# A change to a kernel

A Trainium2 kernel in raw Bass. Each change is traced through the code before it is run; then its result is given, and at the end why.

## The inputs

From the reference program:

~~~python
kernel_name = 'mk_adj_resnorm_d2_adj_r2_35a902'
_drawn_inputs = setup_inputs
def setup_inputs(seed: int=0):
    np.random.seed(seed)
    _w = jnp.asarray
    def _rec_inputs():
        import jax
        import jax.numpy as jnp
        _gk = jax.random.key(seed)
        x = 7.22e-05 + 1 * jax.random.normal(jax.random.fold_in(_gk, 1), (4096, 256), jnp.float32)
        _w = (1.0 + jnp.arange(4096, dtype=jnp.float32)) ** (-0.5)
        _w = _w / _w.mean()
        _pij = jnp.clip(0.00390625 * _w[:, None] * _w[None, :], 0.0, 1.0)
        _a = jax.random.uniform(jax.random.fold_in(_gk, 2), (4096, 4096)) < _pij
        _a = jnp.logical_or(_a, jnp.eye(4096, dtype=bool))
        _af = _a.astype(jnp.float32)
        _af = _af * jax.random.uniform(jax.random.fold_in(_gk, 3), (4096, 4096), jnp.float32, 0.05, 1)
        adj = _af
        return (x, adj)
    x, adj = _rec_inputs()
    def _L0_gnn_setup():
        import jax, jax.numpy as jnp
        import numpy as np
        N = 8192
        F_IN = 256
        F_OUT = 256
        key = jax.random.key(seed)
        k = jax.random.split(key, 6)
        h = jax.random.normal(k[0], (N, F_IN), dtype=jnp.float32)
        adj = jax.random.uniform(k[1], (N, N), dtype=jnp.float32)
        W_neigh = jax.random.normal(k[2], (F_OUT, F_IN), dtype=jnp.float32) * (1.0 / np.sqrt(F_IN))
        b_neigh = jax.random.normal(k[3], (F_OUT,), dtype=jnp.float32) * 0.01
        W_self = jax.random.normal(k[4], (F_OUT, F_IN), dtype=jnp.float32) * (1.0 / np.sqrt(F_IN))
        b_self = jax.random.normal(k[5], (F_OUT,), dtype=jnp.float32) * 0.01
        return {'h': h, 'adj': adj, 'W_neigh': W_neigh, 'b_neigh': b_neigh, 'W_self': W_self, 'b_self': b_self}
    _L0_gnn_all = _L0_gnn_setup()
    _L0_gnn_in = {k: v for k, v in _L0_gnn_all.items() if k in ('W_neigh', 'b_neigh', 'W_self', 'b_self')}
    del _L0_gnn_all
    def _L1_gnn_setup():
        import jax, jax.numpy as jnp
        import numpy as np
        N = 4096
        DIN = 256
        DOUT = 256
        key = jax.random.key(seed)
        k1, k2, k3 = jax.random.split(key, 3)
        x = jax.random.normal(k1, (N, DIN), dtype=jnp.float32)
        adj = jax.random.uniform(k2, (N, N), dtype=jnp.float32)
        W = jax.random.normal(k3, (DIN, DOUT), dtype=jnp.float32) * (1.0 / np.sqrt(DIN))
        b = jnp.zeros((DOUT,), dtype=jnp.float32)
        return {'x': x, 'adj': adj, 'W': W, 'b': b}
    _L1_gnn_all = _L1_gnn_setup()
    _L1_gnn_in = {k: v for k, v in _L1_gnn_all.items() if k in ('W', 'b')}
    del _L1_gnn_all
    return {'x': x, 'adj': adj, 'L0_gnn_W_neigh': _L0_gnn_in['W_neigh'], 'L0_gnn_b_neigh': _L0_gnn_in['b_neigh'], 'L0_gnn_W_self': _L0_gnn_in['W_self'], 'L0_gnn_b_self': _L0_gnn_in['b_self'], 'L1_gnn_W': _L1_gnn_in['W'], 'L1_gnn_b': _L1_gnn_in['b']}
def setup_inputs(seed=0):
    import zlib
    import numpy as np
    out = dict(_drawn_inputs(seed))
    spreads = {'L1_gnn_b': (0.0, 0.1)}
    factors = {'L0_gnn_b_neigh': 8.0, 'L0_gnn_b_self': 8.0}
    for name, (base, spread) in spreads.items():
        noise = np.random.default_rng([zlib.crc32(name.encode()), seed]).standard_normal(out[name].shape)
        drawn = base * np.exp(spread * noise) if base else spread * noise
        out[name] = jnp.asarray(drawn.astype(out[name].dtype))
    for name, factor in factors.items():
        out[name] = (out[name] * factor).astype(out[name].dtype)
    return out
~~~

## The kernel

This version passes the check below. Lines that stand in the diff are not repeated here, as marked.

~~~python
import numpy as np
import concourse.bass as bass
from concourse import mybir
from contextlib import ExitStack
N = 4096
F = 256
P = 128
FH = F // P
JT = N // P
IB = 512
NB = N // IB
TB = IB // P
UJ = 2
NU = JT // UJ
UW = UJ * IB
RING = 4
# ... lines 17 to 22 stand in the diff
def build(nc, x_nat, xt_in, adj_in, wn_in, bn_in, ws_in, bs_in, w1_in, b1_in, out):
    f32 = mybir.dt.float32
    f32r = mybir.dt.float32r
    ALU = mybir.AluOpType
    ACT = mybir.ActivationFunctionType
    ctx = ExitStack()
    with ctx:
        def sb(name, shape, dt=f32):
            return ctx.enter_context(nc.sbuf_tensor(name, shape, dt))
        def sem(name):
            return ctx.enter_context(nc.semaphore(name))
        x1_dram = nc.dram_tensor("x1_scratch", [NB, TB, P, F], f32, kind="Internal").ap()
        xs = sb("xs", [P, JT, 2, F], f32r)
        zs = sb("zs", [P, ZOWN, 2, F], f32r)
        raw = sb("raw", [P, RING, UW])
        hi = sb("hi", [P, RING, UW], f32r)
        lo = sb("lo", [P, RING, UW], f32r)
        acc = sb("acc", [P, 2, UW])
        st_hi = sb("st_hi", [P, FH, IB], f32r)
        st_lo = sb("st_lo", [P, FH, IB], f32r)
        xt = sb("xt_sb", [P, FH, IB])
        wn = sb("wn_sb", [P, 2, FH, F], f32r)
        ws = sb("ws_sb", [P, 2, FH, F], f32r)
        w1_hi, w1_lo = xs[:, TB], xs[:, TB + 1]
        res = sb("res", [P, TB, F])
        tt = sb("tt", [P, TB, F])
        bias0 = sb("bias0", [P, F])
        bias1 = sb("bias1", [P, F])
        bias_s = sb("bias_s", [P, F])
        ones = sb("ones", [P, 1])
        marks = sb("marks", [P, 3])
        root_in = sb("root_in", [P, 2 * TB])
        root = sb("root", [P, 2 * TB])
        inv_root = sb("inv_root", [P, 2 * TB])
        newton = sb("newton", [P, 2 * TB])
        rstd = inv_root[:, 0:TB]
        pos = sb("pos", [P, TB])
        rdeg = sb("rdeg", [P, TB])
        d_all = sb("d_all", [P, JT])
        d_cur = sb("d_cur", [P, TB])
        stats = sb("stats", [P, TB, 6])
        mv = sb("mv", [P, TB, 2])
        sums = sb("sums", [P, TB])
        nmean = sb("nmean", [P, TB])
        squares = sb("squares", [P, TB])
        nmr = sb("nmr", [P, TB])
# ... lines 69 to 75 stand in the diff
        tt_stored = sem("tt_stored")
        ones_set = sem("ones_set")
        xh_ready, xl_ready = sem("xh_ready"), sem("xl_ready")
        wh_ready, wl_ready = sem("wh_ready"), sem("wl_ready")
        xth_ready, xtl_ready = sem("xth_ready"), sem("xtl_ready")
        h_ready, l_ready, acc_done = sem("h_ready"), sem("l_ready"), sem("acc_done")
        acc_folded = sem("acc_folded")
        unit_done = sem("unit_done")
        sth_ready, stl_ready = sem("sth_ready"), sem("stl_ready")
        rs_summed, rs_copied = sem("rs_summed"), sem("rs_copied")
        tile_done, tile_read = sem("tile_done"), sem("tile_read")
        root_ready, root_taken = sem("root_ready"), sem("root_taken")
        mean_ready, squares_ready = sem("mean_ready"), sem("squares_ready")
        norm_ready = sem("norm_ready")
        x1_ready, zh_ready, z_ready = sem("x1_ready"), sem("zh_ready"), sem("z_ready")
        half_done, y_ready = sem("half_done"), sem("y_ready")
        dve_chain = sem("dve_chain")
        block = ctx.enter_context(nc.Block())
        def slot(u):
            return u % RING
        def is_last(e):
            return isinstance(e, int) and e == NB - 1
# ... lines 98 to 104 stand in the diff
            return (res, tt)[c % 2][:, :, :]
        def z_tile(t, e):
# ... lines 107 to 112 stand in the diff
            return (w1_lo if part else w1_hi)[:, k, :]
        def stationary(layer, part, jt, f):
            if layer == 0:
                return xs[:, jt, part, f * P:(f + 1) * P]
            src = zs[:, jt] if jt < ZOWN else xs[:, jt - ZOWN]
            return src[:, part, f * P:(f + 1) * P]
        def layers(eng, one_block, last_epilogue):
            for layer in range(2):
                one_block(layer, 0, 0, None if layer == 0 else (0, NB - 1))
                with eng.Fori(1, NB - 1, 2) as b:
                    one_block(layer, b, 1, (layer, b - 1))
                    one_block(layer, b + 1, 0, (layer, b))
                one_block(layer, NB - 1, 1, (layer, NB - 2))
            last_epilogue((1, NB - 1))
        @block.sync
# ... lines 128 to 146 stand in the diff
                sp.dma_start(xt[:, :, :], xt_in[b]).then_inc(xt_full, 16)
            def load_residual(layer, e):
                if layer == 1:
                    sp.wait_ge(tt_stored, (NB + 1) * 16)
                rows = x_nat[e] if layer == 0 else x1_dram[e].rearrange("t p f -> p t f")
                sp.dma_start(res[:, :, :], rows).then_inc(res_full, 16)
            def one_block(layer, b, parity, epi):
# ... lines 154 to 160 stand in the diff
                        else:
                            sp.wait_ge(l_ready, g0 + (u - RING + 1))
                        if layer == 0 or (is_first(b) and u < RING):
                            sp.wait_ge(acc_done, g0 + (u - RING + 1))
                    sp.dma_start(raw[:, slot(u), :], adj_in[b, u]).then_inc(raw_full[slot(u)], 16)
# ... lines 166 to 186 stand in the diff
        def _(pool):
            pool.memset(ones[:, :], 1.0).then_inc(ones_set, 1)
            pool.memset(marks[:, 0:1], 0.0).then_inc(tt_stored, 16)
        @block.scalar
        def _(act):
            def split_hi(dst, src):
                return act.activation(dst, src, ACT.Copy)
            def prologue(b, v):
                if v == xt_unit(b):
                    act.wait_ge(xt_full, (b + 1) * 16)
                    if not is_first(b):
                        act.wait_ge(tile_done, b * TB)
                    split_hi(st_hi[:, :, :], xt[:, :, :]).then_inc(xth_ready, 1)
            def before_unit(n, parity, v):
                if v == 3:
                    act.wait_ge(unit_done, (n + 1) * NU)
                    split_hi(st_hi[:, :, :], ps_main[parity][:, :, :]).then_inc(sth_ready, 1)
            def square_tiles(n, pair):
                act.wait_ge(mean_ready, n * 2 + (pair + 1))
                for t in (2 * pair, 2 * pair + 1):
                    act.activation(ps_epi[:, t, 0:F], tt[:, t, :], ACT.Square, bias=nmean[:, t:t + 1],
                                   accum_out=squares[:, t:t + 1]).then_inc(squares_ready, 1)
            def norm_tile(n, t):
                if t == 0:
                    act.wait_ge(norm_ready, n + 1)
                act.activation(tt[:, t, :], tt[:, t, :], ACT.Identity, bias=nmr[:, t:t + 1],
                               scale=rstd[:, t:t + 1]).then_inc(x1_ready, 1)
            def z_hi(n, e, t):
                act.wait_ge(x1_ready, n * TB + (t + 1))
                act.activation(z_tile(t, e)[:, 0, 0, :], tt[:, t, :], ACT.Copy,
                               scale=d_cur[:, t:t + 1]).then_inc(zh_ready, 1)
            def after_unit(layer, e, v):
                n = e + layer * NB
                if v in (8, 10):
                    square_tiles(n, v // 2 - 4)
                if v == 11:
                    act.wait_ge(root_ready, n + 1)
                    m = 2 * TB if layer == 0 else TB
                    act.activation(root[:, 0:m], root_in[:, 0:m], ACT.Sqrt).then_inc(root_taken, 1)
                if v == 13:
                    norm_tile(n, 0)
                    norm_tile(n, 1)
                    if layer == 0:
                        z_hi(n, e, 0)
                if v == 14:
                    norm_tile(n, 2)
                    norm_tile(n, 3)
                    if layer == 0:
                        z_hi(n, e, 1)
                if v == 15:
                    if layer == 0:
                        z_hi(n, e, 2)
                        z_hi(n, e, 3)
                    act.wait_ge(x1_ready, (n + 1) * TB)
                    dst = (x1_dram if layer == 0 else out)[e]
                    act.dma_start(dst.rearrange("t p f -> p t f"), tt[:, :, :]).then_inc(tt_stored, 16)
            def one_block(layer, b, parity, epi):
                g0 = b * NU + layer * NB * NU
# ... lines 245 to 259 stand in the diff
                            split_hi(ws[:, 0], xt[:, :, F:2 * F]).then_inc(wh_ready, 1)
                    else:
                        before_unit(epi[1] + epi[0] * NB, 1 - parity, u)
                        if layer == 1 and is_first(b) and u == 6:
                            act.wait_ge(w1_full, 16)
                            split_hi(w1_hi, xt[:, :, 0:F]).then_inc(wh_ready, 1)
                    if layer == 0:
                        prologue(b, u)
                    if epi is None and u < WHOLE:
                        continue
                    act.wait_ge(raw_full[slot(u)], (k0 + (u // RING + 1)) * 16)
                    if not (epi is None and u < RING):
                        act.wait_ge(unit_done, g0 + (u - RING + 1))
                    split_hi(hi[:, slot(u), :], raw[:, slot(u), :]).then_inc(h_ready, 1)
# ... lines 274 to 291 stand in the diff
        LINKS = (2 + 2 * TB + 4, 1 + TB + 4)
        @block.vector
        def _(dve):
            links = [0, 0]
            def link(ins):
                links[0] += 1
                return ins.then_inc(dve_chain, 1)
            def linked(but=0):
                dve.wait_ge(dve_chain, links[1] + links[0] - but)
            def split_lo(dst, src, hi_part):
                return dve.tensor_tensor(dst, src, hi_part.bitcast(f32), ALU.subtract)
            def prologue(b, v, p):
                if (v, p) == (xt_unit(b), 1):
                    dve.wait_ge(xth_ready, b + 1)
                    split_lo(st_lo[:, :, :], xt[:, :, :], st_hi[:, :, :]).then_inc(xtl_ready, 1)
            def begin(layer, e):
                links[0], links[1] = 0, e * LINKS[layer] + (NB * LINKS[0] if layer else 0)
            def degrees(e, p):
                sums_of_rows = ps_epi[:, TB - 1, 0:TB]
                if p == 0:
                    dve.wait_ge(rs_summed, e + 1)
                    link(dve.tensor_scalar(rdeg[:, :], sums_of_rows, EPS_DEG, None, ALU.add))
                if p == 1:
                    dve.tensor_scalar(pos[:, :], sums_of_rows, 0.0, None, ALU.is_gt)
                    linked()
                    link(dve.reciprocal(rdeg[:, :], rdeg[:, :]))
                if p == 2:
                    dve.tensor_scalar(root_in[:, TB:2 * TB], sums_of_rows, TINY, None, ALU.max)\
                       .then_inc(rs_copied, 1)
            def scale_product(layer, n, t):
                dve.wait_ge(tile_done, n * TB + (t + 1))
                if t == 0:
                    dve.wait_ge(tt_stored, (n + 1) * 16)
                    linked()
                ins = dve.scalar_tensor_tensor(
                    out=tt[:, t, :], in0=ps_epi[:, t, 0:F], scalar=(rdeg, d_cur)[layer][:, t:t + 1],
                    in1=(bias0, bias1)[layer][:, :], op0=ALU.mult, op1=ALU.add)
                if layer == 0:
                    link(ins)
                else:
                    ins.then_inc(tile_read, 1)
            def add_self(n, t):
                linked()
                dve.tensor_tensor(tt[:, t, :], ps_epi[:, t, F:2 * F], tt[:, t, :], ALU.add)\
                   .then_inc(tile_read, 1)
            def add_residual(n, t):
                if t == 0:
                    dve.wait_ge(res_full, (n + 1) * 16)
                dve.wait_ge(tile_read, n * TB + (t + 1))
                link(dve.scalar_tensor_tensor(out=tt[:, t, :], in0=tt[:, t, :], scalar=0.0, in1=res[:, t, :],
                                              op0=ALU.max, op1=ALU.add, accum_out=sums[:, t:t + 1]))
            def negate_means(pair):
                linked()
                at = slice(2 * pair, 2 * pair + 2)
                dve.tensor_scalar(nmean[:, at], sums[:, at], -1.0 / F, None, ALU.mult).then_inc(mean_ready, 1)
            def root_argument(n):
                dve.wait_ge(squares_ready, (n + 1) * TB)
                dve.tensor_scalar(root_in[:, 0:TB], squares[:, :], 1.0 / F, EPS_NORM, ALU.mult, ALU.add)\
                   .then_inc(root_ready, 1)
            def newton_step(layer, n, step):
                m = 2 * TB if layer == 0 else TB
                r, q, a = inv_root[:, 0:m], newton[:, 0:m], root_in[:, 0:m]
                if step == 0:
                    dve.wait_ge(root_taken, n + 1)
                    link(dve.reciprocal(r, root[:, 0:m]))
                if step == 1:
                    linked()
                    link(dve.scalar_tensor_tensor(out=q, in0=a, scalar=-0.5, in1=r, op0=ALU.mult, op1=ALU.mult))
                if step == 2:
                    linked()
                    link(dve.tensor_tensor(q, q, r, ALU.mult))
                if step == 3:
                    linked()
                    link(dve.scalar_tensor_tensor(out=r, in0=q, scalar=1.5, in1=r, op0=ALU.add, op1=ALU.mult))
            def norm_scales(layer, e):
                linked()
                if layer == 0:
                    r_sum = inv_root[:, TB:2 * TB]
                    dve.tensor_tensor(d_cur[:, :], r_sum, pos[:, :], ALU.mult)
                    dve.tensor_tensor(d_all[:, bass.ds(e * TB, TB)], r_sum, pos[:, :], ALU.mult)
                dve.tensor_tensor(nmr[:, :], nmean[:, :], rstd, ALU.mult).then_inc(norm_ready, 1)
            def z_lo(n, e, t):
                dve.wait_ge(zh_ready, n * TB + (t + 1))
                z = z_tile(t, e)
                dve.scalar_tensor_tensor(out=z[:, 0, 1, :], in0=tt[:, t, :], scalar=d_cur[:, t:t + 1],
                                         in1=z[:, 0, 0, :].bitcast(f32), op0=ALU.mult,
                                         op1=ALU.subtract).then_inc(z_ready, 1)
            def epilogue(layer, e, parity, v, p):
                n = e + layer * NB
                if (v, p) == (0, 0):
                    begin(layer, e)
                if (v, p) == (0, 1) and layer == 0:
                    dve.wait_ge(acc_done, (e + 1) * NU)
                    a = acc[:, parity, :]
                    dve.tensor_tensor(a[:, 0:IB], a[:, 0:IB], a[:, IB:UW], ALU.add).then_inc(acc_folded, 1)
                if (v, p) == (3, 0):
                    dve.wait_ge(sth_ready, n + 1)
                    split_lo(st_lo[:, :, :], ps_main[parity][:, :, :], st_hi[:, :, :]).then_inc(stl_ready, 1)
                if v == 4 and layer == 0:
                    degrees(e, p)
                if (v, p) == (4, 0) and layer == 1:
                    link(dve.tensor_copy(d_cur[:, :], d_all[:, bass.ds(e * TB, TB)]))
                if 5 <= v < 5 + TB:
                    if p == 0:
                        scale_product(layer, n, v - 5)
                    if p == 1 and layer == 0:
                        add_self(n, v - 5)
                    if p == 2:
                        add_residual(n, v - 5)
                if v in (7, 9) and p == 1:
                    negate_means((v - 7) // 2)
                if (v, p) == (11, 0):
                    root_argument(n)
                if (v, p) == (11, 2):
                    newton_step(layer, n, 0)
                if v == 12:
                    newton_step(layer, n, p + 1)
                if (v, p) == (13, 0):
                    norm_scales(layer, e)
                if v == 15 and layer == 0:
                    z_lo(n, e, p)
                    if p == 2:
                        z_lo(n, e, 3)
            def one_block(layer, b, parity, epi):
                g0 = b * NU + layer * NB * NU
                def place(u, p):
                    if epi is not None:
                        epilogue(*epi, 1 - parity, u, p)
                    if layer == 0:
# ... lines 421 to 432 stand in the diff
                        if u == 15:
                            dve.wait_ge(bias_full, 48)
                            dve.tensor_tensor(bias0[:, :], bias0[:, :], bias_s[:, :], ALU.add)
                    elif layer == 1 and is_first(b) and u == 6:
                        dve.wait_ge(wh_ready, 3)
# ... lines 438 to 443 stand in the diff
                        split_lo(lo[:, slot(u), :], raw[:, slot(u), :], hi[:, slot(u), :]).then_inc(l_ready, 1)
                    place(u, 1)
                    if layer == 0:
                        a = acc[:, parity, :]
                        if u == 1:
                            dve.tensor_tensor(a, raw[:, slot(0), :], raw[:, slot(1), :], ALU.add)\
                               .then_inc(acc_done, 2)
                        if u > 1:
                            dve.wait_ge(acc_done, g0 + u)
                            dve.tensor_tensor(a, a, raw[:, slot(u), :], ALU.add).then_inc(acc_done, 1)
                    place(u, 2)
                assert epi is None or links[0] == LINKS[epi[0]], links
            def last_epilogue(epi):
                layer, e = epi
# ... lines 458 to 489 stand in the diff
        def _(pe):
            def product(ps, rows, weight):
                passes = [(st_hi, 0), (st_hi, 1), (st_lo, 0)]
                for k in range(FH):
                    for q, (st, part) in enumerate(passes):
                        last = pe.matmul(ps, st[:, k, rows], weight(part, k),
                                         start=(k == 0 and q == 0), stop=(k == FH - 1 and q == 2))
                return last
            def prologue(b, u):
                t = u - xt_unit(b)
                if 0 <= t < TB:
                    if t == 0:
                        pe.wait_ge(wl_ready, 2)
                        pe.wait_ge(xtl_ready, b + 1)
                    product(ps_epi[:, t, F:2 * F], slice(t * P, (t + 1) * P), lambda part, k: ws[:, part, k, :])
            def epilogue(layer, e, parity, u):
                n = e + layer * NB
                if u == 0 and layer == 0:
                    pe.wait_ge(acc_folded, e + 1)
                    pe.wait_ge(ones_set, 1)
                    for t in range(TB):
                        last = pe.matmul(ps_epi[:, TB - 1, t:t + 1], acc[:, parity, t * P:(t + 1) * P],
                                         ones[:, :], start=True, stop=True)
                    last.then_inc(rs_summed, 1)
                if 1 <= u < 1 + TB:
                    t = u - 1
                    if t == 0:
                        pe.wait_ge(stl_ready, n + 1)
                    if t == TB - 1 and layer == 0:
                        pe.wait_ge(rs_copied, e + 1)
                    product(ps_epi[:, t, 0:F], slice(t * P, (t + 1) * P),
                            lambda part, k: moving_weight(layer, part, k)).then_inc(tile_done, 1)
# ... lines 522 to 571 stand in the diff
    from concourse.bass_utils import run_bass_kernel_spmd
    as_np = np.asarray
    x, adj = as_np(x), as_np(adj)
    def contraction_rows(w):
        return np.ascontiguousarray(w.reshape(FH, P, F).transpose(1, 0, 2))
    arrays = {
        "x_nat": np.ascontiguousarray(x.reshape(NB, TB, P, F).transpose(0, 2, 1, 3)),
        "xt": np.ascontiguousarray(x.T.reshape(FH, P, NB, IB).transpose(2, 1, 0, 3)),
        "adj_t": np.ascontiguousarray(adj.T.reshape(NU, UJ, P, NB, IB).transpose(3, 0, 2, 1, 4))
                   .reshape(NB, NU, P, UW),
        "wn": contraction_rows(as_np(L0_gnn_W_neigh).T),
        "bn": as_np(L0_gnn_b_neigh),
        "ws": contraction_rows(as_np(L0_gnn_W_self).T),
        "bs": as_np(L0_gnn_b_self),
        "w1": contraction_rows(as_np(L1_gnn_W)),
        "b1": as_np(L1_gnn_b),
    }
    nc = bacc.Bacc("TRN2", target_bir_lowering=False, num_devices=1)
    args = [nc.dram_tensor(name, a.shape, mybir.dt.from_np(a.dtype), kind="ExternalInput").ap()
            for name, a in arrays.items()]
    out = nc.dram_tensor("out", (NB, TB, P, F), mybir.dt.float32, kind="ExternalOutput").ap()
    build(nc, *args, out)
    r = run_bass_kernel_spmd(nc, [arrays], core_ids=[0])
    return r.results[0]["out"].reshape(N, F)
~~~

## The check

Each version is built for the chip and then run in the instruction-level simulator with its race detector on. The run must end, and the outputs must be finite and agree with the reference within bounds. A version can fail by a data race, a semaphore race, a deadlock, NaN or inf, wrong values, a read of memory that it has not written, or a refusal by the build. The simulator fills memory that was never written with NaN and refuses most reads of bytes that still belong to an earlier tile. The race detector takes semaphore waits and drains, with what follows from them, as order. Queue order serves between TensorE's matmuls and transposes, except in the row-tile case below; on another engine it does not order a compute instruction's write after an earlier compute instruction's read, whatever the distance. It also counts as data races, when nothing orders them, two engines on one PSUM bank and 32-partition quadrant, reads included; two matmuls from different row tiles of one tiling mode into one bank and quadrant; and two Pool instructions in which different Q7 cores both read or both write the same 16 partitions, the cores being counted from each operand's start partition. A wait on an engine's compute instruction covers its earlier compute instructions. Most reads of SBUF or PSUM bytes last written under another tensor's name are refused, padding included.

## Change 1, to the kernel above

~~~diff
--- before.py
+++ after.py
@@ -17,6 +17,10 @@
 XC = 4
 WHOLE = XC // UJ
 ZOWN = JT - TB
+HB = IB // 2
+HT = TB // 2
+TAIL = NU - RING
+WARM = 7
 EPS_DEG = 1e-5
 EPS_NORM = 1e-5
 TINY = 1e-35
@@ -69,7 +73,10 @@
         ps_main = [ctx.enter_context(nc.psum_tensor(f"ps_main{i}", [P, FH, IB], f32)) for i in range(2)]
         ps_epi = ctx.enter_context(nc.psum_tensor("ps_epi", [P, TB, 2 * F], f32))
         raw_full = [sem(f"raw_full{s}") for s in range(RING)]
-        x_first_full = [sem(f"x_first_full{u}") for u in range(WHOLE)]
+        raw_head = sem("raw_head")
+        x_first_full = [sem(f"x_first_full{i}") for i in range(3)]
+        warm_set = sem("warm_set")
+        part_ready, whole_ready = sem("part_ready"), sem("whole_ready")
         x_full = [sem(f"x_full{s}") for s in range(2)]
         wn_full, ws_full, w1_full, bias_full = sem("wn_full"), sem("ws_full"), sem("w1_full"), sem("bias_full")
         xt_full, res_full = sem("xt_full"), sem("res_full")
@@ -98,7 +105,7 @@
         def is_first(b):
             return isinstance(b, int) and b == 0
         def xt_unit(b):
-            return 10 if is_first(b) else 9
+            return 11 if is_first(b) else 9
         def x_stage(c):
             if c == 0:
                 return acc[:, 1, :].rearrange("p (t f) -> p t f", t=XC)
@@ -107,6 +114,10 @@
             if is_last(e):
                 return xs[:, t:t + 1]
             return zs[:, bass.ds(e * TB + t, 1)]
+        def partial(f):
+            return xt[:, f, 0:HB]
+        def whole(f):
+            return xt[:, f, HB:IB]
         def moving_weight(layer, part, k):
             if layer == 0:
                 return wn[:, part, k, :]
@@ -128,19 +139,17 @@
         def _(sp):
             def load_x(c):
                 if c >= 3:
-                    sp.wait_ge(xl_ready, c - 1)
+                    sp.wait_ge(xl_ready, c - 2)
                 sp.dma_start(x_stage(c), x_nat[c]).then_inc(x_full[c % 2], 16)
-            def load_x_first(half):
-                at = slice(half * UJ, (half + 1) * UJ)
-                sp.dma_start(x_stage(0)[:, at, :], x_nat[0, :, at, :]).then_inc(x_first_full[half], 16)
             def load_weights():
                 sp.dma_start(xt[:, :, 0:F], wn_in).then_inc(wn_full, 16)
                 sp.dma_start(xt[:, :, F:2 * F], ws_in).then_inc(ws_full, 16)
+            def load_biases():
                 for dst, src in ((bias0, bn_in), (bias_s, bs_in), (bias1, b1_in)):
                     sp.dma_start(dst[:, :], src.rearrange("(a n) -> a n", a=1).to_broadcast([P, F]))\
                       .then_inc(bias_full, 16)
             def load_xt(b, u):
-                if u != (8 if is_first(b) else 3):
+                if u != (11 if is_first(b) else 3):
                     return
                 if is_first(b):
                     sp.wait_ge(wl_ready, 2)
@@ -154,7 +163,9 @@
                 g0 = b * NU + layer * NB * NU
                 for u in range(NU):
                     if epi is None and u == 0:
-                        load_x_first(0)
+                        sp.dma_start(raw[:, 0, 0:IB], adj_in[0, 0, :, 0:IB]).then_inc(raw_head, 16)
+                        sp.dma_start(raw[:, 0, IB:UW], adj_in[0, 0, :, IB:UW]).then_inc(raw_full[0], 16)
+                        continue
                     if not (epi is None and u < RING):
                         if epi is None and u - RING < WHOLE:
                             sp.wait_ge(unit_done, u - RING + 1)
@@ -166,21 +177,23 @@
                     if layer == 0:
                         load_xt(b, u)
                     if epi is None:
-                        if u == 0:
-                            load_x_first(1)
-                        elif u % 2 == 1 and u < NU - 1:
+                        if u % 2 == 1 and u < NU - 1:
                             load_x((u + 1) // 2)
-                        if u == 4:
+                        if u == 8:
                             load_weights()
+                        if u == 12:
+                            load_biases()
                     elif u == 2:
                         load_residual(*epi)
                         if layer == 1 and is_first(b):
                             sp.dma_start(xt[:, :, 0:F], w1_in).then_inc(w1_full, 16)
             def last_epilogue(epi):
                 load_residual(*epi)
-                for t in range(TB // 2):
-                    sp.wait_ge(y_ready, t + 1)
+                for t in range(HT):
+                    sp.wait_ge(x1_ready, (2 * NB - 1) * TB + t + 1)
                     sp.dma_start(out[NB - 1, t], tt[:, t, :]).then_inc(tt_stored, 16)
+                sp.wait_ge(y_ready, 1)
+                sp.dma_start(out[NB - 1, HT], tt[:, HT, :]).then_inc(tt_stored, 16)
                 sp.wait_ge(tt_stored, (2 * NB + TB) * 16)
             layers(sp, one_block, last_epilogue)
         @block.gpsimd
@@ -245,15 +258,15 @@
                 k0 = b * (NU // RING) + layer * NB * (NU // RING)
                 for u in range(NU):
                     if epi is None:
-                        if u % 2 == 0:
+                        if u % 2 == 0 and u > 0:
                             c = u // 2
-                            if c == 0:
-                                for full in x_first_full:
-                                    act.wait_ge(full, 16)
-                            else:
-                                act.wait_ge(x_full[c % 2], 16 * ((c + 1) // 2))
+                            act.wait_ge(x_full[c % 2], 16 * ((c + 1) // 2))
                             split_hi(xs[:, c * XC:(c + 1) * XC, 0, :], x_stage(c)).then_inc(xh_ready, 1)
-                        if u == 7:
+                        if u == NU - 1:
+                            for full in x_first_full:
+                                act.wait_ge(full, 16)
+                            split_hi(xs[:, 0:XC, 0, :], x_stage(0)).then_inc(xh_ready, 1)
+                        if u == 8:
                             act.wait_ge(wn_full, 16)
                             split_hi(wn[:, 0], xt[:, :, 0:F]).then_inc(wh_ready, 1)
                             act.wait_ge(ws_full, 16)
@@ -274,18 +287,38 @@
                     if epi is not None:
                         after_unit(*epi, u)
             def last_epilogue(epi):
-                for f in range(FH):
+                def stationary_hi(f):
                     act.wait_ge(half_done, f + 1)
-                    split_hi(st_hi[:, f, :], ps_main[1][:, f, :]).then_inc(sth_ready, 1)
-                act.wait_ge(root_ready, 2 * NB)
-                act.activation(root[:, 0:TB], root_in[:, 0:TB], ACT.Sqrt).then_inc(root_taken, 1)
-                act.wait_ge(norm_ready, 2 * NB)
-                for t in range(TB // 2, TB):
+                    split_hi(st_hi[:, f, 0:HB], ps_main[1][:, f, 0:HB]).then_inc(sth_ready, 1)
+                def keep_partial(f):
+                    act.wait_ge(stl_ready, 2 * NB + f)
+                    act.activation(partial(f), ps_main[1][:, f, HB:IB], ACT.Copy).then_inc(part_ready, 1)
+                def stationary_hi_late(f):
+                    act.wait_ge(whole_ready, f + 1)
+                    split_hi(st_hi[:, f, HB:IB], whole(f)).then_inc(sth_ready, 1)
+                def square_root(h):
+                    act.wait_ge(root_ready, 2 * NB + h)
+                    at = slice(h * HT, (h + 1) * HT)
+                    act.activation(root[:, at], root_in[:, at], ACT.Sqrt).then_inc(root_taken, 1)
+                def normalise(h, t):
+                    act.wait_ge(norm_ready, 2 * NB + h)
                     act.activation(tt[:, t, :], tt[:, t, :], ACT.Identity, bias=nmr[:, t:t + 1],
                                    scale=rstd[:, t:t + 1]).then_inc(x1_ready, 1)
-                for i, t in enumerate(range(TB // 2, TB)):
-                    act.wait_ge(x1_ready, (2 * NB - 1) * TB + i + 1)
-                    act.dma_start(out[NB - 1, t], tt[:, t, :]).then_inc(tt_stored, 16)
+                stationary_hi(0)
+                stationary_hi(1)
+                keep_partial(0)
+                keep_partial(1)
+                square_root(0)
+                stationary_hi_late(0)
+                stationary_hi_late(1)
+                normalise(0, 0)
+                normalise(0, 1)
+                square_root(1)
+                normalise(1, TB - 1)
+                act.wait_ge(x1_ready, (2 * NB - 1) * TB + HT + 1)
+                act.dma_start(out[NB - 1, TB - 1], tt[:, TB - 1, :]).then_inc(tt_stored, 16)
+            for i, at in enumerate((slice(0, 1), slice(1, 2), slice(2, XC))):
+                act.dma_start(x_stage(0)[:, at, :], x_nat[0, :, at, :]).then_inc(x_first_full[i], 16)
             act.wait_ge(ones_set, 1)
             act.activation(marks[:, 1:2], ones[:, :], ACT.Copy).then_inc(h_ready, WHOLE)
             layers(act, one_block, last_epilogue)
@@ -421,12 +454,15 @@
                         prologue(b, u, p)
                 for u in range(NU):
                     if epi is None:
-                        if u % 2 == 0:
+                        if u % 2 == 0 and u > 0:
                             c = u // 2
                             at = slice(c * XC, (c + 1) * XC)
-                            dve.wait_ge(xh_ready, c + 1)
+                            dve.wait_ge(xh_ready, c)
                             split_lo(xs[:, at, 1, :], x_stage(c), xs[:, at, 0, :]).then_inc(xl_ready, 1)
-                        if u == 7:
+                        if u == NU - 1:
+                            dve.wait_ge(xh_ready, JT // XC)
+                            split_lo(xs[:, 0:XC, 1, :], x_stage(0), xs[:, 0:XC, 0, :]).then_inc(xl_ready, 1)
+                        if u == 8:
                             for i, (w, cols) in enumerate(((wn, slice(0, F)), (ws, slice(F, 2 * F)))):
                                 dve.wait_ge(wh_ready, i + 1)
                                 split_lo(w[:, 1], xt[:, :, cols], w[:, 0]).then_inc(wl_ready, 1)
@@ -438,6 +474,8 @@
                         split_lo(w1_lo, xt[:, :, 0:F], w1_hi).then_inc(wl_ready, 1)
                     place(u, 0)
                     if epi is None and u < WHOLE:
+                        if u == 0:
+                            dve.wait_ge(raw_head, 16)
                         dve.wait_ge(raw_full[slot(u)], 16)
                     else:
                         dve.wait_ge(h_ready, g0 + (u + 1))
@@ -458,32 +496,61 @@
                 n = e + layer * NB
                 begin(layer, e)
                 link(dve.tensor_copy(d_cur[:, :], d_all[:, e * TB:(e + 1) * TB]))
-                for f in range(FH):
+                def stationary_lo(f):
                     dve.wait_ge(sth_ready, n + 1 + f)
-                    split_lo(st_lo[:, f, :], ps_main[1][:, f, :], st_hi[:, f, :]).then_inc(stl_ready, 1)
-                for t in range(TB + 2):
-                    if t < TB:
-                        scale_product(layer, n, t)
-                    if 1 <= t <= TB:
-                        add_residual(n, t - 1)
-                    if t >= 2:
-                        linked(but=1)
-                        link(dve.bn_stats(stats[:, t - 2, :], tt[:, t - 2, :]))
-                linked()
-                for t in range(TB):
-                    last = dve.bn_aggr(mv[:, t, :], stats[:, t, :])
-                link(last)
-                linked()
-                dve.tensor_scalar(root_in[:, 0:TB], mv[:, :, 1], EPS_NORM, None, ALU.add).then_inc(root_ready, 1)
-                for step in range(4):
-                    newton_step(layer, n, step)
-                linked()
-                dve.scalar_tensor_tensor(out=nmr[:, :], in0=mv[:, :, 0], scalar=-1.0, in1=rstd,
-                                         op0=ALU.mult, op1=ALU.mult).then_inc(norm_ready, 1)
-                dve.wait_ge(norm_ready, 2 * NB)
-                for t in range(TB // 2):
-                    dve.tensor_scalar(tt[:, t, :], tt[:, t, :], rstd[:, t:t + 1], nmr[:, t:t + 1],
-                                      ALU.mult, ALU.add).then_inc(y_ready, 1)
+                    split_lo(st_lo[:, f, 0:HB], ps_main[1][:, f, 0:HB], st_hi[:, f, 0:HB]).then_inc(stl_ready, 1)
+                def add_partial(f):
+                    dve.wait_ge(part_ready, f + 1)
+                    dve.wait_ge(half_done, FH + f + 1)
+                    dve.tensor_tensor(whole(f), ps_main[0][:, f, 0:HB], partial(f), ALU.add).then_inc(whole_ready, 1)
+                def stationary_lo_late(f):
+                    dve.wait_ge(sth_ready, n + 1 + FH + f)
+                    split_lo(st_lo[:, f, HB:IB], whole(f), st_hi[:, f, HB:IB]).then_inc(stl_ready, 1)
+                def statistics(t):
+                    linked(but=1 if t % HT == 0 else 0)
+                    link(dve.bn_stats(stats[:, t, :], tt[:, t, :]))
+                def rows(h):
+                    t = h * HT
+                    scale_product(layer, n, t)
+                    scale_product(layer, n, t + 1)
+                    add_residual(n, t)
+                    add_residual(n, t + 1)
+                    statistics(t)
+                    statistics(t + 1)
+                    linked()
+                    dve.bn_aggr(mv[:, t, :], stats[:, t, :])
+                    link(dve.bn_aggr(mv[:, t + 1, :], stats[:, t + 1, :]))
+                    linked()
+                    at = slice(t, t + HT)
+                    dve.tensor_scalar(root_in[:, at], mv[:, at, 1], EPS_NORM, None, ALU.add).then_inc(root_ready, 1)
+                def scales(h):
+                    at = slice(h * HT, (h + 1) * HT)
+                    r, q, a = inv_root[:, at], newton[:, at], root_in[:, at]
+                    dve.wait_ge(root_taken, 2 * NB + h)
+                    link(dve.reciprocal(r, root[:, at]))
+                    linked()
+                    link(dve.scalar_tensor_tensor(out=q, in0=a, scalar=-0.5, in1=r, op0=ALU.mult, op1=ALU.mult))
+                    linked()
+                    link(dve.tensor_tensor(q, q, r, ALU.mult))
+                    linked()
+                    link(dve.scalar_tensor_tensor(out=r, in0=q, scalar=1.5, in1=r, op0=ALU.add, op1=ALU.mult))
+                    linked()
+                    dve.scalar_tensor_tensor(out=nmr[:, at], in0=mv[:, at, 0], scalar=-1.0, in1=r,
+                                             op0=ALU.mult, op1=ALU.mult).then_inc(norm_ready, 1)
+                stationary_lo(0)
+                stationary_lo(1)
+                rows(0)
+                add_partial(0)
+                stationary_lo_late(0)
+                scales(0)
+                add_partial(1)
+                stationary_lo_late(1)
+                rows(1)
+                scales(1)
+                dve.wait_ge(norm_ready, 2 * NB + 1)
+                dve.tensor_scalar(tt[:, HT, :], tt[:, HT, :], rstd[:, HT:HT + 1], nmr[:, HT:HT + 1],
+                                  ALU.mult, ALU.add).then_inc(y_ready, 1)
+            dve.memset(xs[:, JT - 1, :, :].bitcast(f32), 0.0).then_inc(warm_set, 1)
             dve.memset(marks[:, 2:3], 0.0).then_inc(l_ready, WHOLE)
             layers(dve, one_block, last_epilogue)
         @block.tensor
@@ -522,50 +589,85 @@
             def one_block(layer, b, parity, epi):
                 g0 = b * NU + layer * NB * NU
                 ps = ps_main[parity]
-                for u in range(NU):
+                ends = layer == 1 and is_last(b)
+                if epi is None:
+                    pe.wait_ge(warm_set, 1)
+                    for _ in range(WARM):
+                        pe.matmul(ps_main[1][:, 0, :], xs[:, JT - 1, 0, 0:P], xs[:, JT - 1, :, :].rearrange("p a f -> p (a f)"),
+                                  start=True, stop=True)
+                elif layer == 0:
+                    pe.wait_ge(xl_ready, JT // XC)
+                for u in range(TAIL if ends else NU):
                     if epi is None and u < WHOLE:
-                        pe.wait_ge(x_first_full[u], 16)
-                        pe.wait_ge(raw_full[slot(u)], 16)
-                        for f, q in [(f, q) for f in range(FH) for q in range(UJ)]:
+                        for q, f in [(q, f) for q in range(UJ) for f in range(FH)]:
+                            if f == 0:
+                                if u == 0:
+                                    pe.wait_ge(x_first_full[q], 16)
+                                    pe.wait_ge(raw_full[0] if q else raw_head, 16)
+                                elif q == 0:
+                                    pe.wait_ge(x_first_full[2], 16)
+                                    pe.wait_ge(raw_full[slot(u)], 16)
                             jt = u * UJ + q
                             last = pe.matmul(ps[:, f, :], x_stage(0)[:, jt, f * P:(f + 1) * P],
                                              raw[:, slot(u), q * IB:(q + 1) * IB], start=(jt == 0), stop=False)
                         last.then_inc(unit_done, 1)
                         continue
                     if epi is None and u % 2 == 0:
-                        pe.wait_ge(xl_ready, u // 2 + 1)
+                        pe.wait_ge(xl_ready, u // 2)
                     if layer == 1 and epi[0] == 0:
                         pe.wait_ge(z_ready, UJ * (u + 1))
                     if layer == 1 and epi[0] == 1 and u == 0:
                         pe.wait_ge(wl_ready, 3)
                     pe.wait_ge(l_ready, g0 + (u + 1))
-                    ends = layer == 1 and is_last(b) and u == NU - 1
                     for f, q in [(f, q) for f in range(FH) for q in range(UJ)]:
                         jt = u * UJ + q
                         cols = slice(q * IB, (q + 1) * IB)
                         for i, (part, mov) in enumerate(((0, hi), (0, lo), (1, hi))):
                             last = pe.matmul(ps[:, f, :], stationary(layer, part, jt, f), mov[:, slot(u), cols],
                                              start=(jt == 0 and i == 0), stop=(jt == JT - 1 and i == 2))
-                        if ends and q == UJ - 1:
-                            last.then_inc(half_done, 1)
-                    if not ends:
-                        last.then_inc(unit_done, 1)
+                    last.then_inc(unit_done, 1)
                     if epi is not None:
                         epilogue(*epi, 1 - parity, u)
                     if layer == 0:
                         prologue(b, u)
             def last_epilogue(epi):
                 n = 2 * NB - 1
-                passes = [(st_hi, 0), (st_hi, 1), (st_lo, 0)]
-                for k in range(FH):
-                    pe.wait_ge(stl_ready, n + 1 + k)
-                    for t in range(TB):
-                        for q, (st, part) in enumerate(passes):
+                g0 = n * NU
+                def half_unit(h, f, u):
+                    if (h, f) == (0, 0):
+                        pe.wait_ge(z_ready, UJ * (u + 1))
+                        pe.wait_ge(l_ready, g0 + (u + 1))
+                    for q in range(UJ):
+                        jt = u * UJ + q
+                        cols = slice(q * IB + h * HB, q * IB + (h + 1) * HB)
+                        for i, (part, mov) in enumerate(((0, hi), (0, lo), (1, hi))):
+                            last = pe.matmul(ps_main[1 - h][:, f, 0:HB], stationary(1, part, jt, f),
+                                             mov[:, slot(u), cols], start=(h == 1 and jt == TAIL * UJ and i == 0),
+                                             stop=(jt == JT - 1 and i == 2))
+                    if u == NU - 1:
+                        last.then_inc(half_done, 1)
+                def half_product(h, k):
+                    pe.wait_ge(stl_ready, n + 1 + h * FH + k)
+                    for t in range(h * HT, (h + 1) * HT):
+                        for q, (st, part) in enumerate(((st_hi, 0), (st_hi, 1), (st_lo, 0))):
                             last = pe.matmul(ps_epi[:, t, 0:F], st[:, k, t * P:(t + 1) * P],
                                              moving_weight(1, part, k),
                                              start=(k == 0 and q == 0), stop=(k == FH - 1 and q == 2))
                         if k == FH - 1:
                             last.then_inc(tile_done, 1)
+                for f in range(FH):
+                    for u in range(TAIL, NU):
+                        half_unit(0, f, u)
+                half_unit(1, 0, TAIL)
+                half_unit(1, 0, TAIL + 1)
+                half_product(0, 0)
+                half_product(0, 1)
+                half_unit(1, 0, TAIL + 2)
+                half_unit(1, 0, TAIL + 3)
+                for u in range(TAIL, NU):
+                    half_unit(1, 1, u)
+                half_product(1, 0)
+                half_product(1, 1)
             layers(pe, one_block, last_epilogue)
 def kernel(x, adj, L0_gnn_W_neigh, L0_gnn_b_neigh, L0_gnn_W_self, L0_gnn_b_self, L1_gnn_W, L1_gnn_b):
     import concourse.bacc as bacc
~~~

### Trace

1. The hunks in order.
- Constants: HB=256, HT=2, TAIL=12, WARM=7.
- Semaphores: new `raw_head`, three `x_first_full`, `warm_set`, `part_ready`, `whole_ready`.
- `xt_unit(0)` goes from 10 to 11.
- `partial(f)` and `whole(f)` are the two halves of `xt[:, f]`.
- SP: the `load_x` wait becomes `c - 2`; biases load at u=12; `load_xt` of block 0 moves from u=8 to 11; unit 0 is two DMAs; weights move from u=4 to 8; the tail stores wait on `x1_ready`.
- ACT: the chunk-0 split moves to u=15 and the weight split to u=8; new tail; ACT loads x chunk 0.
- DVE: the same moves; new tail; a memset of `xs[:, 31]`.
- PE: warm-up matmuls into `ps_main[1]`; the last block stops at u=11; the tail runs in halves over both `ps_main` tensors.

2. Counts of `xh_ready` and `xl_ready`. Chunks 1..7 are split at u=2..14, so chunk c raises the count to c; chunk 0 makes 8 at u=15. DVE waits `xh_ready` c, PE waits `xl_ready` `u // 2`, SP waits `c - 2` before reusing a stage. Later layer-0 blocks wait 8, and JT//XC is 8. These agree.

3. Is `x_stage(0)`, which is `acc[:, 1]`, overwritten before the late split? Block 1 writes `acc[:, 1]` on DVE at u=1, after the u=15 `split_lo` that reads it. Before that write DVE waits `h_ready` 17 at u=0. ACT raised 17 after waiting `unit_done` ≥ 13, PE's unit 12, which waited `l_ready` 13. At u=1 DVE waits `h_ready` 18, behind `unit_done` 14, behind `l_ready` 14, which is DVE's u=13 `split_lo`. The chunk-0 read comes later, at u=15, so these waits do not cover it.

4. Other waits before that write. DVE's last wait on its own work in block 0 is `acc_done` ≥ 15 at u=15. That count is reached by the u=14 add, issued before the chunk-0 split. In block 1, `place(0, 1)` runs `epilogue(0, 0, 0, 0, 1)` with `dve.wait_ge(acc_done, (e + 1) * NU)` = 16. That is the u=15 add, issued after the chunk-0 `split_lo`, and a wait covers earlier instructions. ACT's read is covered by `xh_ready` 8, PE's reads by `unit_done` through `h_ready`. The suspicion of step 3 closes on this wait.

5. `xt` in block 0. SP issues the weights at u=8 after raw unit 8, which needs `l_ready` 5. ACT splits them at u=8, DVE raises `wl_ready` to 2, SP at u=11 waits 2 and loads `xt`. ACT at u=11 waits `xt_full` before `hi` of unit 11; SP's unit 11 needs only `l_ready` 8 and `acc_done` 8. No cycle forms. PE's prologue covers t=0..3 at u=11..14.

6. Warm-up. The memset writes `xs[:, 31]` through an f32 bitcast of the same tensor; PE waits `warm_set`. The operands are f32r `[128,128]` and `[128,512]`, one bank of output. Whether the builder accepts an f32-typed producer for an f32r operand, the Trainium skill does not say. ACT rewrites `xs[:, 28:32]` at u=14 after waiting `unit_done` ≥ 10 at u=13, which covers the warm matmuls. Block 1 opens `ps_main[1]` with `start=(jt == 0 and i == 0)`.

7. Unit 0. PE waits `x_first_full[0]` and `raw_head` for q=0, `x_first_full[1]` and `raw_full[0]` for q=1, `x_first_full[2]` at u=1. `raw_full[0]` still gets 16 per fill. SP's `continue` skips `load_xt(0, 0)`, which returned at once anyway.

8. `unit_done` in the last block. g0=240 and PE stops at 252. ACT's largest wait is 240+12 = 252. It is met.

9. PSUM groups in the tail. Each `ps_main[i][:, f]` is 512 fp32, one bank. For h=0 the matmuls add onto columns 0:256 of `ps_main[1]` with start false, bits set by units 0..11. Columns 256:512 keep the partial sum. For h=1 a fresh group starts at jt=24 in `ps_main[0][:, f, 0:HB]`. Block 6's readers of that bank are covered by PE's `stl_ready` 15 wait. The Trainium skill, "PSUM — Partial Sum Buffer", states that `last_mm` has no observable effect on hardware, so there the unstopped half reads as data.

10. Bank sharing on `ps_main[1]`. ACT's `stationary_hi(f)` waits `half_done` f+1, DVE's `stationary_lo(f)` waits `sth_ready` 16+f, and `keep_partial(f)` waits `stl_ready` 16+f. Each bank passes PE, ACT, DVE, ACT in order, and PE does not write it again.

11. `xt` reuse. `partial` is written after `stl_ready` 16, later than DVE's `split_lo(w1_lo, xt...)`. `whole(f)` waits `part_ready` and `half_done` 3+f. `stationary_hi_late` waits `whole_ready`, and `stationary_lo_late` waits `sth_ready` 18+f. All are ordered.

12. Deadlock in the tail? PE `half_product(0, k)` needs `stl_ready` 16 and 17, given first by DVE. `rows(0)` needs `tile_done` 61, 62. `add_partial(0)` needs `half_done` 3, which PE gives without further waits. ACT's `square_root(0)` needs `rows(0)`; `stationary_hi_late(0)` needs `add_partial(0)`. `scales(0)` needs `root_taken` 16, given earlier. `stationary_hi_late(1)` needs `add_partial(1)`, which follows `scales(0)`. `normalise(0)` then has `norm_ready` 16. `rows(1)` needs `stl_ready` 19, from `sth_ready` 19. No cycle.

13. `z_ready` in `half_unit`: values 26..32, long reached; 32 is the total.

14. `ps_epi[:, t]` is one bank per t. Block 6's DVE and ACT uses precede DVE's `stl_ready` 16 and ACT's `sth_ready` 16. `st_hi` writes: ACT waits `half_done` 1, behind PE's block-6 products.

15. DVE chain. `statistics(t)` with `but=1` waits for `add_residual(t)`, then `but=0` for everything. `rows(1)` writes other slices. `scales(1)` writes `newton[:, 2:4]` and `inv_root[:, 2:4]` while ACT reads `rstd[:, 0:2]`; disjoint. Writes to `nmr`, `inv_root` and `tt` follow `tt_stored` 256, behind ACT's block-6 norms.

16. Stores and `tt_stored`. `x1_ready` stands at 60; `normalise(0, ·)` gives 61 and 62 for SP, `normalise(1, 3)` gives 63, and ACT waits 60+2+1 = 63. `y_ready` 1 covers t=2. The total is 16 + 15·16 + 4·16 = 320 = (16+4)·16. The only earlier tail wait is 256, and DVE passes it before any tail store can issue. `bias_full` 48 is waited at u=15, and SP issues at u=12 after needing `l_ready` 9.

17. Weighing. No printed line leaves an access unordered and no wait is unreachable. The riskiest new access is block 1's write to `acc[:, 1]` after the late chunk-0 read, closed by `dve.wait_ge(acc_done, (e + 1) * NU)`. The remaining doubt is the bitcast memset at build time. The forecast is a pass.

Verdict before the run: it passes the check (chance of passing: 77 in 100).

### Result

The version passed the check.

## Why change 1 passed

A near version failed with a data race:

~~~text
PsumBankConflict: PSUM bank conflict (core 0): Activation READ(ps_main1) and the earlier DVE READ(ps_main1) both use PSUM bank 2, partitions 0-31, and nothing orders them: the earlier instruction is DVE instruction #780 and engine Activation is only synchronized with DVE instructions through #778.
Prior Instruction I-2963 : DVE TensorTensor wait:S[sth_ready]>=16 out=[dt.float32r@st_lo_set:[[1024, 128], [1, 256]]] in=[dt.float32@ps_main1_set:[[1024, 128], [1, 256]], dt.float32@st_hi_set:[[1024, 128], [1, 256]]] op=AluOpType.subtract  update:S[stl_ready]++1
[cut]
~~~

From that version to this one:

~~~diff
--- before.py
+++ after.py
@@ -292,4 +292,5 @@
                     split_hi(st_hi[:, f, 0:HB], ps_main[1][:, f, 0:HB]).then_inc(sth_ready, 1)
                 def keep_partial(f):
+                    act.wait_ge(stl_ready, 2 * NB + f)
                     act.activation(partial(f), ps_main[1][:, f, HB:IB], ACT.Copy).then_inc(part_ready, 1)
                 def stationary_hi_late(f):
~~~

The tightest place is the tail's sharing of `ps_main[1][:, f]`, one 512-column fp32 bank. DVE's `stationary_lo(f)` reads columns `0:HB` and ACT's `keep_partial(f)` reads `HB:IB`. The bytes are disjoint and both accesses are reads. The deciding rule is that two engines on one bank and quadrant must be ordered anyway. It comes from the check, and the Trainium skill, "PSUM — Partial Sum Buffer", agrees: on trn2 a ScalarE read and a VectorE read collide even on disjoint columns.

The line that keeps it right is `act.wait_ge(stl_ready, 2 * NB + f)`. Blocks n=0..14 leave `stl_ready` at 15, so 16+f is the increment of `stationary_lo(f)`. Each bank then passes PE (`half_done` f+1), ACT, DVE (`sth_ready` 16+f), ACT.

The near version lacks that wait. Its message names I-2963, a subtract into `st_lo` with `wait:S[sth_ready]>=16`, which is `stationary_lo(0)`. The Activation instruction is cut from the message. It can only be `keep_partial(0)`: `stationary_hi(0)` precedes I-2963 through `sth_ready`, and ACT has no other later read of that bank. Without the wait, ACT's latest wait before that copy is `half_done` 2, a PE count that does not cover DVE #780; the message has ACT synchronized only through #778. Behaviour on a chip: not run.

The trace in hindsight. Step 10 decided it: it named the `stl_ready` 16+f wait that the near version lacks. Step 17 ranked the `acc[:, 1]` write as riskiest instead; its closing wait, `acc_done` 16, recounts correctly.

Step 16 is false in "The only earlier tail wait is 256": SP's `last_epilogue` calls `load_residual`, which waits `tt_stored` (8+1)·16 = 144. That value was reached long before, so the finding stands.

Step 8 stands: the DVE lines before `split_lo(lo...)` are printed in the diff, and in the last block they wait `h_ready`, not `unit_done`. Step 1 is not exact in saying that SP's tail stores wait on `x1_ready`: the third waits `y_ready` 1, as step 16 has it. The result settles step 6's doubt: the build accepted the bitcast memset of `xs[:, 31]`.

To carry over. When a change splits one PSUM bank by columns between ScalarE and VectorE, list every access per bank and find a semaphore wait between each pair on different engines, read against read included. Recount that the waited value covers the instruction that touches that same bank, for example as its own increment or that of a later compute instruction of its engine.
